# A change to a kernel

A Trainium2 kernel in raw Bass. Each change is traced through the code before it is run; then its result is given, and at the end why.

## The inputs

From the reference program:

~~~python
kernel_name = 'mk_flamingo_gated_d1_seqx_r4_4e4fe0'
~~~

The reference program's inputs, by name, type and shape:

~~~text
x: float32 [2, 1024, 256]
ctx_768: float32 [2, 64, 192]
g_xattn: float32 [1]
g_ffn: float32 [1]
L0_xattn_g_x: float32 [256]
L0_xattn_b_x: float32 [256]
L0_xattn_g_c: float32 [192]
L0_xattn_b_c: float32 [192]
L0_xattn_Wq: float32 [256, 1024]
L0_xattn_Wk: float32 [192, 1024]
L0_xattn_Wv: float32 [192, 1024]
L0_xattn_Wo: float32 [1024, 256]
L0_ffn_router_w: float32 [256, 8]
L0_ffn_router_b: float32 [8]
L0_ffn_w1: float32 [8, 256, 512]
L0_ffn_b1: float32 [8, 512]
L0_ffn_w2: float32 [8, 512, 256]
L0_ffn_b2: float32 [8, 256]
L0_ffn_sw1: float32 [2, 256, 512]
L0_ffn_sb1: float32 [2, 512]
L0_ffn_sw2: float32 [2, 512, 256]
L0_ffn_sb2: float32 [2, 256]
~~~

## The kernel

This version passes the check below. Parts that the changes do not touch are left out, as marked.

~~~python
import numpy as np
import concourse.bass as bass
from concourse import mybir
from contextlib import ExitStack
F32 = mybir.dt.float32
F32R = mybir.dt.float32r
I32 = mybir.dt.int32
U32 = mybir.dt.uint32
ALU = mybir.AluOpType
ACT = mybir.ActivationFunctionType
AX = mybir.AxisListType
P = 128
BATCH, SEQ, D = 2, 1024, 256
TOK = BATCH * SEQ
NT = TOK // P
TPB = SEQ // P
KD = D // P
H, DH, CTX, CDIM = 16, 64, 64, 192
NPAIR = H // 2
HJ = H * CTX
KC, CK = 2, CDIM // 2
E, S, HID = 8, 2, 512
HC = HID // P
SHC = S * HC
TOPK = 2
SLOT_TILES = TOK * TOPK // P + E - 1
SLOTS = SLOT_TILES * P
SUB = 256
TPS = SUB // P
NSUB = TOK // SUB
EARLY = 6
PAIRS = SHC // 2
# ... lines 33 to 36 left out
BIAS_ROWS = E + S
GROUPS = ((0, 4), (4, 8), (8, NT))
# ... lines 39 to 41 left out
COPIES = 3
GAP = 32
def build(nc, x, ctx, g_xattn, g_ffn, g_x, b_x, g_c, b_c, Wq, Wk, Wv, Wo,
          router_w, router_b, w1, b1, w2, b2, sw1, sb1, sw2, sb2, out):
    st = ExitStack()
    with st:
        def sb(name, shape, dt=F32):
            return st.enter_context(nc.sbuf_tensor(name, shape, dt))
        def sem(name):
            return st.enter_context(nc.semaphore(name))
        psum = st.enter_context(nc.psum_tensor("psum", [P, 8 * BANK], F32))
        bank = [psum[:, i * BANK:(i + 1) * BANK] for i in range(8)]
        x_slot = nc.dram_tensor("x_slot", [SLOTS, ROW], F32, kind="Internal").ap()
        y_tok = nc.dram_tensor("y_tok", [TOPK * TOK + SLOTS, D], F32, kind="Internal").ap()
        HT_WORDS, W_WORDS, SW_WORDS = SHC * SUB, E * HC * D, S * KD * HID
        AT_X = 0
        AT_COLS = AT_X + NT * D
        AT_Y = AT_COLS + 2 * KD * SUB
        AT_YT = AT_Y + NT * ROW
        AT_W = AT_YT + KD * TOK
        AT_SW = AT_W + 2 * W_WORDS
        AT_STEP = AT_SW + 4 * SW_WORDS
# ... lines 64 to 74 left out
        xs_all = at_words("xs_all", [P, NT, D], AT_X)
# ... lines 76 to 78 left out
        A = split("A", [P, BATCH, KD, HJ], AT_W, AT_W + A_WORDS)
        VW = split("VW", [P, BATCH, NPAIR, D], AT_W + 2 * A_WORDS, AT_W + 3 * A_WORDS)
        w1_raw = at_words("w1_raw", [P, E, KD, HID], AT_W)
        w1_s = split("w1", [P, E, KD, HID], AT_W + W_WORDS, AT_W)
        w2_raw = at_words("w2_raw", [P, E, HC, D], AT_W2)
        w2_s = split("w2", [P, E, HC, D], AT_W2_HI, AT_W2)
# ... lines 85 to 87 left out
        sw2_s = [v[:, SW_WORDS:].rearrange("p (m n) -> p m n", m=SHC) for v in sw_s]
# ... lines 89 to 92 left out
        def row_of(word, specs):
            got = []
            for name, shape, dt in specs:
                got.append(at_words(name, shape, word, dt))
                word += int(np.prod(shape[1:]))
                word = -(-word // 8) * 8
            return got, word
        (ctx_sb, cn, cnT, kbd, wqT), end = row_of(AT_W + 2 * A_WORDS, [
            ("ctx_sb", [P, CDIM], F32), ("cn", [P, CDIM], F32), ("cnT", [P, KC, P], F32),
            ("kbd", [P, NPAIR, BATCH, P], F32), ("wqT", [P, NPAIR, KD, P], F32)])
        assert end <= AT_W + 4 * A_WORDS
        (Eb0, Eb1, half_sum, zbuf, xn_raw, xn_hi, xn_lo, pt_hi, pt_lo, ybuf, yTb, vbd), scratch = row_of(AT_STEP, [
# ... lines 105 to 107 left out
            ("ybuf", [P, 2, D], F32), ("yTb", [P, 2, KD, P], F32), ("vbd", [P, NPAIR, BATCH, P], F32)])
        Eb = (Eb0, Eb1)
        NVEC, NCVEC = SHC + 2 * KD + E * HC, 2 * KC
# ... lines 111 to 117 stand in the diff
             ("iota_e_i", [P, E], I32), ("iota_tile_i", [P, NT], I32), ("iota_slot_i", [P, SLOT_TILES], I32),
             ("iota_e", [P, E], F32), ("iota_tile", [P, NT], F32), ("iota_slot", [P, SLOT_TILES], F32),
             ("oh", [P, TOPK, NT, E], F32), ("chosen", [P, NT, E], F32),
             ("run_t0", [P, PADT + NT, E], F32), ("run_t1", [P, PADT + NT, E], F32),
             ("run_e0", [P, PADE + E], F32), ("run_e1", [P, PADE + E], F32),
# ... lines 123 to 129 stand in the diff
        def shared_buffers(name, cols_at, stage_at):
            return (split(name + "_cols", [P, TPS, KD, P], cols_at, cols_at + KD * SUB),
                    at_words(name + "_stage", [P, 2, 2, SUB], stage_at),
                    split(name + "_hT", [P, SHC, SUB], stage_at + 4 * SUB, stage_at + 4 * SUB + HT_WORDS))
        early = shared_buffers("early", AT_COLS, AT_STEP)
        late = shared_buffers("late", AT_W + W_WORDS, AT_W + W_WORDS + 2 * KD * SUB)
        y_got = at_words("y_got", [P, TOPK, NT, D], AT_W)
        assert TOPK * NT * D <= W_WORDS and 2 * KD * SUB + 4 * SUB + 2 * HT_WORDS <= W_WORDS
        (xsl, xsT_hi, xsT_lo, hs, hr, hr_hi, hr_lo, ysl), end = row_of(AT_STEP, [
            ("xsl", [P, 2, ROW], F32), ("xsT_hi", [P, KD, P], F32R), ("xsT_lo", [P, KD, P], F32R),
            ("hs", [P, HID], F32), ("hr", [P, HC, P], F32), ("hr_hi", [P, 2, HC, P], F32R),
            ("hr_lo", [P, 2, HC, P], F32R), ("ysl", [P, 2, D], F32)])
        assert end <= AT_W2 and 2 * ROW <= 4 * SUB
        ident = sb("ident", [P, P])
# ... lines 144 to 151 left out
        bias_rows = sb("bias_rows", [COPIES * GAP, D], F32R)
        gate = sb("gate", [P, 2])
        tg = sb("tg", [P, 2])
# ... lines 155 to 168 stand in the diff
        emap = sb("emap", [P, SLOT_TILES], I32)
        dest = sb("dest", [P, SLOT_TILES], I32)
        spare = sb("spare", [P, SLOT_TILES], I32)
# ... lines 172 to 179 stand in the diff
        ld_x = [sem(f"ld_x{i}") for i in range(NX)]
        ld_sw, ld_w1, ld_w2 = (sem(n) for n in ("ld_sw", "ld_w1", "ld_w2"))
        consts, consts_a, counters, zeros_ready, zero_filled, rows_zeroed, b2_hi, b2_ready = (
# ... lines 183 to 202 left out
        sw_hi_ready, sw_ready, w1_hi_ready, w1_ready, w2_hi_ready, w2_dve, w2_pool = (
            sem(n) for n in ("sw_hi_ready", "sw_ready", "w1_hi_ready", "w1_ready", "w2_hi_ready", "w2_dve", "w2_pool"))
        route, chosen_ready, count_psum, dif_ready, ex_ready, pos_ready, routed_all = (
            sem(n) for n in ("route", "chosen_ready", "count_psum", "dif_ready", "ex_ready", "pos_ready", "routed_all"))
        cols_hi, cols_ready, comb_ready, ct_psum, bias_hi, cur_ready, sh_psum, sh_raw, sh_hi, sh_lo, acc_psum, acc_free = (
            sem(n) for n in ("cols_hi", "cols_ready", "comb_ready", "ct_psum", "bias_hi", "cur_ready", "sh_psum", "sh_raw",
                             "sh_hi", "sh_lo", "acc_psum", "acc_free"))
        second_choice, scattered = sem("second_choice"), sem("scattered")
# ... lines 211 to 216 left out
        bias_psum, bias_added = sem("bias_psum"), sem("bias_added")
# ... lines 218 to 224 left out
        def at(t):
            return bass.ds(t, 1)
        def peeled(t):
            return isinstance(t, int)
# ... lines 229 to 233 left out
        def attention(eng, step, before={}):
# ... lines 235 to 241 left out
            for i in range(LOOP1, STEPS.stop):
                if i in before:
                    before[i]()
                step(i, i % 2, lambda t: 0 <= t < NT, i)
# ... lines 246 to 267 stand in the diff
        IN_FLIGHT = 4
        assert (ROUTED1 - ROUTED0) % UNROLL == 0
        assert UNROLL % IN_FLIGHT == 0
        def experts(eng):
            regs = [eng.alloc_register(f"expert{n}") for n in range(IN_FLIGHT)]
# ... lines 273 to 280 stand in the diff
                    step(j * UNROLL + (u + ROUTED0), (u + ROUTED0) % 2, u + ROUTED0)
            for s in range(ROUTED1, SLOT_TILES):
                step(s, s % 2, s)
# ... lines 284 to 286 left out
        def _(sp):
# ... lines 288 to 291 left out
            sp.dma_start(xs_all[:, 0:n, :], x_rows[:, 0:n, :]).then_inc(ld_x[0], 16)
            sp.dma_start(wv_sb[0:CK], Wv.rearrange("(k p) n -> p k n", p=CK)).then_inc(ld_v, 16)
            for i in range(1, NX):
                sp.dma_start(xs_all[:, i * n:(i + 1) * n, :], x_rows[:, i * n:(i + 1) * n, :]).then_inc(ld_x[i], 16)
# ... lines 296 to 305 left out
            for n in range(COPIES):
                sp.dma_start(b2_rows[n * GAP:n * GAP + E, :], b2).then_inc(ld_b2, 16)
                sp.dma_start(b2_rows[n * GAP + E:n * GAP + BIAS_ROWS, :], sb2).then_inc(ld_b2, 16)
            sp.wait_ge(zeros_ready, 2)
            sp.dma_start(x_slot_tiles.rearrange("s p d -> p s d"),
                         zero_row[:, :].unsqueeze(1).broadcast_to([P, SLOT_TILES, ROW])).then_inc(zero_filled, 16)
            sp.wait_ge(o_psum, NT)
            sp.dma_start(w1_raw[:, :, :, :], w1.rearrange("e (k p) n -> p e k n", p=P)).then_inc(ld_w1, 16)
# ... lines 314 to 316 left out
            sp.dma_start(w2_raw[:, :, :, :], w2.rearrange("e (m p) n -> p e m n", p=P)).then_inc(ld_w2, 16)
            sp.wait_ge(scattered, 16 * TOPK * NT)
            sp.wait_ge(sh_lo, EARLY * PAIRS)
# ... lines 320 to 336 left out
            with sp.Fori(0, NT // TPS) as t:
                sp.wait_ge(out_ready, t * TPS + TPS)
                tiles = bass.ds(t * TPS, TPS)
                sp.dma_start(out_rows[:, tiles, :], xs_all[:, tiles, :]).then_inc(out_stored, 16)
            sp.wait_ge(out_stored, 16 * NT // TPS)
        @block.gpsimd
        def _(pool):
# ... lines 344 to 353 left out
            nc.gpsimd.tensor_scalar(vec[:, :], mvc[:, 1:2], EPS, None, ALU.add).then_inc(cve_ready, 1)
# ... lines 355 to 360 left out
            nc.gpsimd.iota(spare[:, :], [[P, SLOT_TILES]], base=TOPK * TOK, channel_multiplier=1).then_inc(counters, 1)
            nc.gpsimd.memset(comb_cur[:, :, :], 0.0).then_inc(counters, 1)
            nc.gpsimd.memset(zero_row[:, 0:D], 0.0).then_inc(zeros_ready, 1)
            nc.gpsimd.iota(zero_row[:, D:].bitcast(I32), [[1, 1]], base=TOPK * TOK + SLOTS, channel_multiplier=0
                           ).then_inc(zeros_ready, 1)
            def twice(group):
                first, end = GROUPS[group]
# ... lines 368 to 392 left out
            def step(i, par, has, fixed):
                q = 1 - par
                if has(i + 1):
                    pool.wait_ge(exp_ready, i + 2)
                    if fixed is None or i >= 0:
                        pool.wait_ge(sum_ready, i + 1)
                    nc.gpsimd.tensor_tensor(half_sum[:, :, :], Eb[q][:, :, 0:CTX // 2], Eb[q][:, :, CTX // 2:], ALU.add
                                            ).then_inc(half_ready, 1)
                if has(i - 1):
                    pool.wait_ge(mv2_ready, i)
                    nc.gpsimd.tensor_tensor(ve2[:, q:q + 1], mv2[:, q, 1:2], eps_col[:, :], ALU.add).then_inc(ve2_ready, 1)
                    pool.wait_ge(ve2_ready, i)
                    nc.gpsimd.tensor_tensor(r2[:, q:q + 1], ve2[:, q:q + 1], minus_half[:, 0:1], ALU.pow
                                            ).then_inc(r2_ready, 1)
                if has(i + 1):
                    pool.wait_ge(rcp_ready, i + 2)
                    for g in range(2):
                        heads = slice(g * H // 2, (g + 1) * H // 2)
                        nc.gpsimd.tensor_tensor(Eb[q][:, heads, :], Eb[q][:, heads, :],
                                                rinv[:, q, heads].unsqueeze(2).broadcast_to([P, H // 2, CTX]), ALU.mult
                                                ).then_inc(p_ready, 1)
                if has(i + 3):
                    pool.wait_ge(xn_hi_ready, i + 4)
                    nc.gpsimd.tensor_tensor(xn_lo[:, q, :, :], xn_raw[:, q, :, :], xn_hi[:, q, :, :].bitcast(F32),
                                            ALU.subtract).then_inc(xn_ready, 1)
                if fixed in SW_STEPS:
                    for n in SW_STEPS[fixed]:
                        piece = slice(n * SW_PIECE, (n + 1) * SW_PIECE)
                        pool.wait_ge(sw_hi_ready, n + 1)
                        nc.gpsimd.tensor_tensor(sw_s[1][:, piece], sw_raw[:, piece], sw_s[0][:, piece].bitcast(F32),
                                                ALU.subtract).then_inc(sw_ready, 1)
            (cols_h, cols_l), stage, (hT_h, hT_l) = early
            def columns_rest(c):
                pool.wait_ge(cols_hi, c + 1)
                nc.gpsimd.tensor_tensor(cols_l[:, :, :, :], yT[:, c * TPS:(c + 1) * TPS, :, :],
                                        cols_h[:, :, :, :].bitcast(F32), ALU.subtract).then_inc(cols_ready, 1)
# ... lines 429 to 456 left out
        def _(act):
# ... lines 458 to 473 left out
            def blocks(dst, n, src, scale):
                act.wait_ge(kv_psum, n + 1)
                g = n % 2
                src = src[:, :].rearrange("p (c b j) -> p c b j", c=NPAIR // 2, b=BATCH)
# ... lines 478 to 485 left out
            nc.scalar.activation(vec_col[:, :], bank[7][:, 0:NVEC], ACT.Copy).then_inc(vec_ready, 1)
# ... lines 487 to 494 left out
            def values_out():
                for n in range(2):
                    blocks(vbd, 2 + n, bank[V_BANKS[n]], 1.0)
                for n, (b, c) in enumerate(VW_ORDER):
                    act.wait_ge(vw_psum, n + 1)
                    nc.scalar.activation(VW[0][:, b, c:c + 2, :],
                                         bank[VW_BANKS[n % len(VW_BANKS)]].rearrange("p (c n) -> p c n", c=2),
                                         ACT.Copy).then_inc(vw_hi, 1)
                act.wait_ge(ld_gate, 32)
                nc.scalar.activation(tg[:, :], gate[:, :], ACT.Tanh).then_inc(tg_ready, 1)
            def step(i, par, has, fixed):
# ... lines 506 to 517 left out
                if has(i + 3):
# ... lines 519 to 526 left out
                    nc.scalar.activation(xn_hi[:, q, :, :], xn_raw[:, q, :, :], ACT.Copy).then_inc(xn_hi_ready, 1)
# ... lines 528 to 533 left out
                if has(i - 1):
# ... lines 535 to 537 left out
                    src = bank[7][:, 0:D].rearrange("p (k n) -> p k n", k=KD)
# ... lines 539 to 543 left out
                if fixed in SW_STEPS:
                    act.wait_ge(ld_sw, 32)
                    for n in SW_STEPS[fixed]:
                        piece = slice(n * SW_PIECE, (n + 1) * SW_PIECE)
                        nc.scalar.activation(sw_s[0][:, piece], sw_raw[:, piece], ACT.Copy).then_inc(sw_hi_ready, 1)
            def columns(c, buffers):
                nc.scalar.activation(buffers[0][0][:, :, :, :], yT[:, bass.ds(c * TPS, TPS), :, :], ACT.Copy
                                     ).then_inc(cols_hi, 1)
            def shared(c, buffers, pairs=range(PAIRS)):
                _, stage, (hT_h, _) = buffers
                for j in pairs:
                    act.wait_ge(sh_psum, c * PAIRS + (j + 1))
                    if not (peeled(c) and c * PAIRS + j < 2):
                        act.wait_ge(sh_lo, c * PAIRS + (j - 1))
                    for u in range(2):
                        last = nc.scalar.activation(stage[:, j % 2, u, :], bank[2 + j][:, u * SUB:(u + 1) * SUB], ACT.Gelu,
                                                    bias=sb1_col[:, 2 * j + u:2 * j + u + 1])
                    last.then_inc(sh_raw, 1)
                    act.wait_ge(sh_raw, c * PAIRS + (j + 1))
                    nc.scalar.activation(hT_h[:, 2 * j:2 * j + 2, :], stage[:, j % 2, :, :], ACT.Copy).then_inc(sh_hi, 1)
            def first_columns():
                act.wait_ge(yt_ready, TPS)
# ... lines 566 to 569 left out
            columns(1, early)
            act.wait_ge(dif_ready, 1)
# ... lines 572 to 599 stand in the diff
                                     ).then_inc(xt_hi, 1)
            def output(s, par):
# ... lines 602 to 604 left out
                nc.scalar.activation(ysl[:, par, :], bank[6 + par][:, 0:D], ACT.Copy).then_inc(ye_ready, 1)
            def step(s, par, *_):
                if not peeled(s) or s + 1 < SLOT_TILES:
                    turned(s + 1, 1 - par)
                else:
                    act.wait_ge(h_psum, SLOT_TILES)
                    columns(EARLY, late)
                if not peeled(s) or s >= 2:
                    output(s - 2, par)
                act.wait_ge(ht_psum, s + 1)
                act.wait_ge(b1_ready, s + 1)
                if not peeled(s) or s >= 1:
                    act.wait_ge(ht_lo, s)
                for m in range(HC):
                    last = nc.scalar.activation(hr[:, m, :], bank[4 + par][:, m * P:(m + 1) * P], ACT.Gelu,
                                                bias=b1_cur[:, par, m:m + 1])
                last.then_inc(ht_raw, 1)
# ... lines 622 to 628 stand in the diff
            for c in range(EARLY + 1, NSUB):
                columns(c, late)
                shared(c, late)
        @block.tensor
        def _(pe):
# ... lines 634 to 659 left out
            nc.tensor.transpose(bank[7][:, 0:NVEC], vec_rows[:, :], ident[0:NVEC, 0:NVEC]).then_inc(vec_psum, 1)
# ... lines 661 to 672 left out
            def values():
# ... lines 674 to 690 left out
                pe.wait_ge(ld_b2, (2 + 2 * COPIES) * 16)
            def step(i, par, has, fixed):
# ... lines 693 to 762 left out
            def hidden(c, buffers, pairs=range(PAIRS)):
                (cols_h, cols_l), _, _ = buffers
                pe.wait_ge(cols_ready, c + 1)
                for j in pairs:
                    if not peeled(c) or c >= 1:
                        pe.wait_ge(sh_raw, (c - 1) * PAIRS + (j + 1))
                    for u in range(2):
                        s, hc = (2 * j + u) // HC, (2 * j + u) % HC
                        n = 0
                        for w_part, x_part in ((sw1_s[0], cols_h), (sw1_s[1], cols_h), (sw1_s[0], cols_l)):
                            for k in range(KD):
                                last = nc.tensor.matmul(bank[2 + j][:, u * SUB:(u + 1) * SUB],
                                                        w_part[:, s, k, hc * P:(hc + 1) * P], x_part[:, :, k, :],
# ... lines 776 to 792 stand in the diff
                        for m in (2 * j, 2 * j + 1):
                            for w_part in w_parts:
                                last = nc.tensor.matmul(bank[6 + t][:, 0:D], h_part[:, m, t * P:(t + 1) * P], w_part[:, m, :],
                                                        start=start and m == 2 * j and w_part is w_parts[0],
                                                        stop=stop and m == 2 * j + 1)
# ... lines 798 to 813 stand in the diff
            attention(pe, step, {-2: fold, -1: values, NT: lambda: hidden_first(0), NT + 1: lambda: hidden_first(1)})
            project(0, early, with_bias=False)
            pe.wait_ge(chosen_ready, 1)
            chosen_flat = chosen[:, :, :].rearrange("p t e -> p (t e)")
            nc.tensor.matmul(bank[0][:, 0:P], before[:, :], chosen_flat, start=True, stop=True)
# ... lines 819 to 844 stand in the diff
                    pe.wait_ge(xt_lo, s - 1)
                for k in range(KD):
                    last = nc.tensor.transpose(bank[par][:, k * P:(k + 1) * P], xsl[:, par, k * P:(k + 1) * P], ident[:, :])
                last.then_inc(xt_psum, 1)
# ... lines 849 to 860 left out
            def step(s, par, u):
                pe.wait_ge(xt_lo, s + 1)
                if not peeled(s) or s >= 2:
                    pe.wait_ge(h_ready, s - 1)
                n, e = 0, expert(u)
                for x_part, w_part in ((xsT_hi, w1_s[0]), (xsT_hi, w1_s[1]), (xsT_lo, w1_s[0])):
                    for k in range(KD):
                        last = nc.tensor.matmul(bank[2 + par][:, :], x_part[:, k, :],
                                                w_part[:, at(e), k, :].rearrange("p e n -> p (e n)"),
                                                start=(n == 0), stop=(n == 3 * KD - 1))
                        n += 1
                last.then_inc(h_psum, 1)
                if not peeled(s) or s + 1 < SLOT_TILES:
                    fetch(s + 1, u + 1)
# ... lines 875 to 881 stand in the diff
                if not peeled(s) or s >= 2:
                    pe.wait_ge(ht_raw, s - 1)
# ... lines 884 to 891 stand in the diff
            fetch(0, 0)
            routed(pe, step)
# ... lines 894 to 896 left out
            hidden(EARLY, late, range(1, PAIRS))
            bias_columns(EARLY)
# ... lines 899 to 905 stand in the diff
            nc.vector.memset(b2_rows[:, :], 0.0).then_inc(rows_zeroed, 1)
            dve.wait_ge(ld_ctx, 16)
# ... lines 908 to 913 left out
            def statistics(first, end):
                for t in range(first, end):
                    if t % (NT // NX) == 0:
                        dve.wait_ge(ld_x[t // (NT // NX)], 16)
                    nc.vector.bn_stats(st1[:, t, :], xs_all[:, t, :]).then_inc(st1_ready, 1)
            def moments(first, end):
                for t in range(first, end):
                    dve.wait_ge(st1_ready, t + 1)
                    nc.vector.bn_aggr(mv1[:, t, :], st1[:, t, :]).then_inc(mv1_ready, 1)
            statistics(*GROUPS[0])
            moments(*GROUPS[0])
            for n in range(4):
                dve.wait_ge(wqt_psum, n + 1)
                src = bank[3 + n].rearrange("p (c k n) -> p c k n", c=2, k=KD)
                nc.vector.tensor_copy(wqT[:, n * 2:(n + 1) * 2, :, :], src).then_inc(wqt_ready, 1)
            dve.wait_ge(r1_ready, 1)
            def fold_rest():
                for n in range(8):
# ... lines 932 to 934 left out
                    part = [a[:, :, k, c * P:(c + 2) * P].rearrange("p b (c n) -> p c b n", c=2) for a in A]
                    nc.vector.tensor_tensor(part[1], bank[n % 4 + 1].rearrange("p (c b n) -> p c b n", c=2, b=BATCH),
                                            part[0].bitcast(F32), ALU.subtract).then_inc(fold_lo, 1)
                    statistics(GROUPS[1][0] + n, GROUPS[1][0] + n + 1)
                moments(*GROUPS[1])
            def values_rest():
                statistics(GROUPS[1][0] + 8, NT)
                moments(*GROUPS[2])
                for n, (b, c) in enumerate(VW_ORDER):
                    dve.wait_ge(vw_psum, n + 1)
                    dve.wait_ge(vw_hi, n + 1)
                    nc.vector.tensor_tensor(VW[1][:, b, c:c + 2, :],
                                            bank[VW_BANKS[n % len(VW_BANKS)]].rearrange("p (c n) -> p c n", c=2),
                                            VW[0][:, b, c:c + 2, :].bitcast(F32), ALU.subtract).then_inc(vw_lo, 1)
                dve.wait_ge(tg_ready, 1)
            def small_things():
                dve.wait_ge(ld_b2, (2 + 2 * COPIES) * 16)
                nc.vector.tensor_copy(bias_rows[:, :], b2_rows[:, :]).then_inc(b2_hi, 1)
# ... lines 953 to 956 left out
                nc.vector.tensor_scalar(half_tg[:, :], tg[:, 1:2], 1.0 / S, None, ALU.mult).then_inc(htg_ready, 1)
# ... lines 958 to 963 left out
            def step(i, par, has, fixed):
                q = 1 - par
                if has(i - 1):
                    dve.wait_ge(o_psum, i)
                    row = xs_all[:, at(i - 1), :].rearrange("p a d -> p (a d)")
# ... lines 969 to 972 left out
                    nc.vector.bn_stats(st2[:, q, :], row).then_inc(st2_ready, 1)
                if has(i + 4):
# ... lines 975 to 979 left out
                    nc.vector.tensor_scalar(zbuf[:, par, :], xs_all[:, at(t), :].rearrange("p a d -> p (a d)"),
                                            mv1[:, at(t), 0:1].rearrange("p a d -> p (a d)"), r1[:, at(t)],
                                            ALU.subtract, ALU.mult).then_inc(z_ready, 1)
# ... lines 983 to 986 left out
                if has(i):
                    dve.wait_ge(pt_psum, i * 2 + 2)
                    dve.wait_ge(pt_hi_ready, i + 1)
                    nc.vector.tensor_tensor(pt_lo[:, :, :], psum[:, 6 * BANK:8 * BANK].rearrange("p (c n) -> p c n", c=NPAIR),
                                            pt_hi[:, :, :].bitcast(F32), ALU.subtract).then_inc(pt_lo_ready, 1)
                if has(i + 1):
                    alone()
                    dve.wait_ge(half_ready, i + 2)
                    nc.vector.tensor_reduce(sm[:, q, :], half_sum[:, :, :], AX.X, ALU.add).then_inc(sum_ready, 1)
                    dve.wait_ge(sum_ready, i + 2)
                    nc.vector.reciprocal(rinv[:, q, :], sm[:, q, :]).then_inc(rcp_ready, 1)
                if has(i - 1):
# ... lines 999 to 1002 left out
                    row = xs_all[:, at(i - 1), :].rearrange("p a d -> p (a d)")
                    nc.vector.tensor_scalar(ybuf[:, q, :], row, mv2[:, q, 0:1], r2[:, q:q + 1], ALU.subtract, ALU.mult
                                            ).then_inc(y_ready, 1)
                if has(i + 2):
# ... lines 1007 to 1009 left out
                    nc.vector.tensor_reduce(mx[:, par, :], scores, AX.X, ALU.max).then_inc(max_ready, 1)
                if has(i - 2):
# ... lines 1012 to 1014 left out
                    nc.vector.tensor_tensor(lg[:, par, :], bank[0][:, 0:E], rb_bc[:, :], ALU.add).then_inc(l_ready, 1)
                    alone()
                    dve.wait_ge(l_ready, i - 1)
                    nc.vector.max(v8[:, par, :], lg[:, par, :]).then_inc(val_ready, 1)
                if has(i + 2):
# ... lines 1020 to 1022 left out
                    nc.vector.tensor_tensor(Eb[par][:, :, :], scores, mx[:, par, :].unsqueeze(2).broadcast_to([P, H, CTX]),
                                            ALU.subtract).then_inc(sub_ready, 1)
                if has(i - 2):
                    alone()
                    dve.wait_ge(val_ready, i - 1)
                    nc.vector.max_index(i8[:, par, :], v8[:, par, :], lg[:, par, :]).then_inc(idx_ready, 1)
            attention(dve, step, {-2: fold_rest, -1: values_rest, LOOP1: small_things})
            def columns_rest(c, buffers):
                cols_h, cols_l = buffers[0]
                dve.wait_ge(cols_hi, c + 1)
                nc.vector.tensor_tensor(cols_l[:, :, :, :], yT[:, bass.ds(c * TPS, TPS), :, :],
                                        cols_h[:, :, :, :].bitcast(F32), ALU.subtract).then_inc(cols_ready, 1)
            def hidden_rest(c, j, buffers):
                _, stage, (hT_h, hT_l) = buffers
                dve.wait_ge(sh_hi, c * PAIRS + (j + 1))
# ... lines 1038 to 1060 stand in the diff
                ins.then_inc(route, 1)
                dve.wait_ge(route, count[0])
            dve.wait_ge(top_kept, 2 * NT)
            dve.wait_ge(htg_ready, 4)
            nc.vector.tensor_tensor(dif[:, :], val[:, :, 1], val[:, :, 0], ALU.subtract).then_inc(dif_ready, 1)
# ... lines 1066 to 1068 left out
            nc.vector.tensor_tensor(chosen[:, :, :], oh[:, 0, :, :], oh[:, 1, :, :], ALU.add).then_inc(chosen_ready, 1)
# ... lines 1070 to 1116 left out
            link(nc.vector.tensor_tensor(place[:, :, :], ohp[:, 0, :, :], ohp[:, 1, :, :], ALU.add))
            nc.vector.tensor_scalar(comb[:, :, 0:E], place[:, :, :], float(S), None, ALU.mult).then_inc(routed_all, 1)
            dve.wait_ge(routed_all, 1)
# ... lines 1120 to 1164 stand in the diff
                nc.vector.tensor_tensor(xsT_lo[:, :, :], bank[par][:, 0:D].rearrange("p (k n) -> p k n", k=KD),
                                        xsT_hi[:, :, :].bitcast(F32), ALU.subtract).then_inc(xt_lo, 1)
            def hidden_left(s, par):
# ... lines 1168 to 1170 left out
            def step(s, par, u):
                if not peeled(s) or s >= 2:
                    dve.wait_ge(ht_raw, s - 1)
                nc.vector.tensor_copy(b1_cur[:, par, :], b1_col[:, bass.ds(expert(u) * HC, HC)]).then_inc(b1_ready, 1)
                dve.wait_ge(h_psum, s + 1)
                nc.vector.tensor_copy(hs[:, :], bank[2 + par][:, :]).then_inc(h_ready, 1)
                if not peeled(s) or s + 1 < SLOT_TILES:
                    fetch(s + 1, u + 1)
                    turned(s + 1, 1 - par)
                else:
# ... lines 1181 to 1193 stand in the diff
                    dve.wait_ge(y_loaded[t // GROUP_OUT], 16 * TOPK)
                dve.wait_ge(acc_free, min(t + 1, EARLY * TPS) + 2)
                row = xs_all[:, t, :]
                for k in range(TOPK):
                    if k:
                        dve.wait_ge(first_added, t + 1)
                    last = k == TOPK - 1 and t < LAST * TPS
                    nc.vector.scalar_tensor_tensor(row, y_got[:, k, t, :], wgt[:, k, t:t + 1], row, ALU.mult, ALU.add
                                                   ).then_inc(out_ready if last else first_added if not k else both_added, 1)
# ... lines 1203 to 1213 stand in the diff
                if c < LAST:
                    columns_rest(c + 1, late)
                    for t in range(GROUP_OUT):
                        add_routed(t)
                else:
                    for t in range(GROUP_OUT + PAIRS * PER_PAIR, NT):
                        add_routed(t)
                    dve.wait_ge(both_added, TPS)
# ... lines 1222 to 1241 left out
~~~

## The check

Each version is built for the chip and then run in the instruction-level simulator with its race detector on. The run must end, and the outputs must be finite and agree with the reference within bounds. A version can fail by a data race, a semaphore race, a deadlock, NaN or inf, wrong values, a read of memory that it has not written, or a refusal by the build. The simulator fills memory that was never written with NaN and refuses most reads of bytes that still belong to an earlier tile.

## Change 1, to the kernel above

~~~diff
--- before.py
+++ after.py
@@ -111,7 +111,7 @@
         PADT, PADE = NT // 2, E // 2
         (zero_row, vec_rows, cvec_rows, b2_rows, st1, ones, before, iota_e_i, iota_tile_i, iota_slot_i, iota_e, iota_tile, iota_slot,
          oh, chosen, run_t0, run_t1, run_e0, run_e1, full_tile, tiles_e, start_e, tot, place, picked, pos_f, passed,
-         emap_f, dif, ex, den), end = row_of(scratch, [
+         emap_f, dif, ex, den, mv1, ve1, ra, rq, rb, r1, mx, sm, rinv, lg, v8, i8), end = row_of(scratch, [
              ("zero_row", [P, ROW], F32), ("vec_rows", [NVEC, P], F32), ("cvec_rows", [NCVEC, CK], F32), ("b2_rows", [COPIES * GAP, D], F32),
              ("st1", [P, NT, 6], F32), ("ones", [P, P], F32),
              ("before", [P, P], F32),
@@ -123,7 +123,10 @@
              ("full_tile", [P, E, NT], F32), ("tiles_e", [P, E], F32), ("start_e", [P, E], F32),
              ("tot", [P, NT, E], F32), ("place", [P, NT, E], F32), ("picked", [P, TOPK, NT, E], F32),
              ("pos_f", [P, TOPK, NT], F32), ("passed", [P, SLOT_TILES, E - 1], F32), ("emap_f", [P, SLOT_TILES], F32),
-             ("dif", [P, NT], F32), ("ex", [P, NT], F32), ("den", [P, NT], F32)])
+             ("dif", [P, NT], F32), ("ex", [P, NT], F32), ("den", [P, NT], F32),
+             ("mv1", [P, NT, 2], F32), ("ve1", [P, NT], F32), ("ra", [P, NT], F32), ("rq", [P, NT], F32),
+             ("rb", [P, NT], F32), ("r1", [P, NT], F32), ("mx", [P, 2, H], F32), ("sm", [P, 2, H], F32),
+             ("rinv", [P, 2, H], F32), ("lg", [P, 2, E], F32), ("v8", [P, 2, 8], F32), ("i8", [P, 2, 8], U32)])
         assert AT_W2 <= scratch and end <= END, (scratch, end, END)
         run_t, run_e = (run_t0, run_t1), (run_e0, run_e1)
         ohp = picked
@@ -155,14 +158,8 @@
         half_tg = sb("half_tg", [P, 1])
         minus_half = sb("minus_half", [P, NT])
         eps_col, warm = sb("eps_col", [P, 1]), sb("warm", [P, 1])
-        mv1 = sb("mv1", [P, NT, 2])
-        ve1 = sb("ve1", [P, NT])
-        ra, rq, rb, r1 = (sb(n, [P, NT]) for n in ("ra", "rq", "rb", "r1"))
         stc, mvc, vec, rc = sb("stc", [P, 6]), sb("mvc", [P, 2]), sb("vec", [P, 1]), sb("rc", [P, 1])
         st2, mv2, ve2, r2 = sb("st2", [P, 2, 6]), sb("mv2", [P, 2, 2]), sb("ve2", [P, 2]), sb("r2", [P, 2])
-        mx, sm, rinv = sb("mx", [P, 2, H]), sb("sm", [P, 2, H]), sb("rinv", [P, 2, H])
-        lg = sb("lg", [P, 2, E])
-        v8, i8 = sb("v8", [P, 2, 8]), sb("i8", [P, 2, 8], U32)
         val = sb("val", [P, NT, TOPK])
         idx = sb("idx", [P, NT, TOPK])
         pos = sb("pos", [P, TOPK, NT], I32)
@@ -172,8 +169,8 @@
         prob = sb("prob", [P, TOPK, NT])
         wgt = sb("wgt", [P, TOPK, NT])
         comb = sb("comb", [P, NT, BIAS_ROWS])
-        comb_cur = sb("comb_cur", [P, TPS, COPIES * GAP])
-        bias_w = sb("bias_w", [COPIES * GAP, SUB], F32R)
+        comb_cur = sb("comb_cur", [P, 2, TPS, COPIES * GAP])
+        bias_w = sb("bias_w", [COPIES * GAP, 2, SUB], F32R)
         ld_ctx, ld_cvec, ld_k, ld_v, ld_q, ld_o, ld_small, ld_gate, ld_b2 = (
             sem(n) for n in ("ld_ctx", "ld_cvec", "ld_k", "ld_v", "ld_q", "ld_o", "ld_small", "ld_gate", "ld_b2"))
         NX = 4
@@ -246,22 +243,17 @@
         SW_PIECE = 2 * SW_WORDS // 8
         SW_STEPS = {-2: (0, 1, 2, 3), LOOP1: (4,), LOOP1 + 1: (5,), LOOP1 + 2: (6,), LOOP1 + 3: (7,)}
         SPLIT = 2
-        W1_FIRST, W1_PER = 2, (E - 2) // (EARLY - 2 - SPLIT)
-        W2_EARLY = range(5, 7)
+        W1_PER = 3
+        W1_REST = E - W1_PER * (EARLY - 2 - SPLIT)
+        W2_EARLY = (5, 6)
         W2_SPLIT = (*W2_EARLY, 7, 1, 2, 3, 4, 0)
-        W2_POOL, W2_DVE = (1, 3), (7, 2, 4, 0)
+        W2_POOL, W2_DVE = (5, 6, 1, 3), (7, 2, 4, 0)
+        W2_BESIDE = {1: 4, 2: 0}
         LATER = (0, 1)
+        DELAY = 3
         HALVES = (range(0, PAIRS // 2), range(PAIRS // 2, PAIRS))
         def turn_of(c):
-            if peeled(c) and c in LATER:
-                return EARLY - 1 - len(LATER) + c
-            return c if peeled(c) and c >= EARLY - 1 else c - len(LATER)
-        def shared_early(eng, step, last):
-            step(SPLIT, slice(0, W1_FIRST), None)
-            with eng.Fori(SPLIT + 1, EARLY - 1) as c:
-                n = c - (SPLIT + 1)
-                step(c, bass.ds(n * W1_PER + W1_FIRST, W1_PER), n)
-            last()
+            return c - len(LATER)
         ROUTED0 = 5
         ROUTED1 = SLOT_TILES - 2
         UNROLL = 4
@@ -273,8 +265,10 @@
             def fetch(s, u):
                 eng.load(regs[u % IN_FLIGHT], emap[0:1, at(s)])
             return (lambda u: eng.snap(regs[u % IN_FLIGHT], min_val=0, max_val=E - 1)), fetch
-        def routed(eng, step):
+        def routed(eng, step, before={}):
             for s in range(ROUTED0):
+                if s in before:
+                    before[s]()
                 step(s, s % 2, s)
             with eng.Fori(0, (ROUTED1 - ROUTED0) // UNROLL) as j:
                 for u in range(UNROLL):
@@ -572,28 +566,29 @@
             nc.scalar.activation(ex[:, :], dif[:, :], ACT.Exp).then_inc(ex_ready, 1)
             shared(1, early)
             columns(2, early)
-            def shared_step(c, experts1, n):
+            def w1_round(experts):
+                for e in experts:
+                    nc.scalar.activation(w1_s[0][:, at(e), :, :], w1_raw[:, at(e), :, :], ACT.Copy
+                                         ).then_inc(w1_hi_ready, 1)
+            def w2_round(e):
+                nc.scalar.activation(w2_s[0][:, e, :, :], w2_raw[:, e, :, :], ACT.Copy).then_inc(w2_hi_ready, 1)
+            act.wait_ge(ld_w1, 16)
+            with act.Fori(SPLIT, EARLY - 2) as c:
                 shared(c, early)
                 columns(c + 1, early)
-                act.wait_ge(ld_w1, 16)
-                nc.scalar.activation(w1_s[0][:, experts1, :, :], w1_raw[:, experts1, :, :], ACT.Copy
-                                     ).then_inc(w1_hi_ready, 1)
-                if n is not None:
-                    act.wait_ge(ld_w2, 16)
-                    act.wait_ge(cols_ready, c + 1)
-                    w2_round(at(n + W2_EARLY.start))
-            def w2_round(e):
-                nc.scalar.activation(w2_s[0][:, e, :, :], w2_raw[:, e, :, :], ACT.Copy).then_inc(w2_hi_ready, 1)
-            def last_early():
-                shared(EARLY - 1, early, HALVES[0])
-                act.wait_ge(cols_ready, EARLY)
-                act.wait_ge(scattered, 16 * TOPK * NT)
-                for e in W2_SPLIT[2:4]:
-                    w2_round(at(e))
-                shared(EARLY - 1, early, HALVES[1])
-                for e in W2_SPLIT[4:]:
-                    w2_round(at(e))
-            shared_early(act, shared_step, last_early)
+                w1_round((c - SPLIT) * W1_PER + n for n in range(W1_PER))
+            shared(EARLY - 2, early)
+            columns(EARLY - 1, early)
+            w1_round(range(E - W1_REST, E))
+            act.wait_ge(ld_w2, 16)
+            act.wait_ge(cols_ready, EARLY - 1)
+            for e in W2_EARLY:
+                w2_round(e)
+            shared(EARLY - 1, early)
+            act.wait_ge(cols_ready, EARLY)
+            act.wait_ge(scattered, 16 * TOPK * NT)
+            for e in (7, 1, 2):
+                w2_round(e)
             def turned(s, par):
                 act.wait_ge(xt_psum, s + 1)
                 nc.scalar.activation(xsT_hi[:, :, :], bank[par][:, 0:D].rearrange("p (k n) -> p k n", k=KD), ACT.Copy
@@ -622,7 +617,8 @@
                 act.wait_ge(ht_raw, s + 1)
                 nc.scalar.activation(hr_hi[:, par, :, :], hr[:, :, :], ACT.Copy).then_inc(ht_hi, 1)
             turned(0, 0)
-            routed(act, step)
+            w2_round(3)
+            routed(act, step, {s: lambda e=e: w2_round(e) for s, e in W2_BESIDE.items()})
             for s in (SLOT_TILES - 2, SLOT_TILES - 1):
                 output(s, s % 2)
             shared(EARLY, late)
@@ -776,17 +772,20 @@
                                                         start=(n == 0), stop=(n == 3 * KD - 1))
                                 n += 1
                     last.then_inc(sh_psum, 1)
-            def bias_columns(c):
+            def bias_columns(c, steps=1):
                 pe.wait_ge(comb_ready, turn_of(c) + 1)
+                for n in range(steps):
+                    for t in range(TPS):
+                        last = nc.tensor.transpose(bank[0][0:COPIES * GAP, n * SUB + t * P:n * SUB + (t + 1) * P],
+                                                   comb_cur[:, n, t, :], ident[:, :])
+                last.then_inc(ct_psum, 1)
+            def later_biases(c):
+                pe.wait_ge(cur_ready, turn_of(c) + 1)
+                pe.wait_ge(bias_added, (c - DELAY) * TPS)
                 for t in range(TPS):
-                    last = nc.tensor.transpose(bank[0][0:COPIES * GAP, t * P:(t + 1) * P], comb_cur[:, t, :], ident[:, :])
-                last.then_inc(ct_psum, 1)
-            def bias_products(c, start, done):
-                pe.wait_ge(cur_ready, turn_of(c) + 1)
-                for t in range(TPS):
-                    nc.tensor.matmul(bank[6 + t][:, 0:D], bias_w[:, t * P:(t + 1) * P], bias_rows[:, :], start=start, stop=True
-                                     ).then_inc(done, 1)
-            def project(c, buffers, with_bias=True):
+                    nc.tensor.matmul(bank[1][:, t * D:(t + 1) * D], bias_w[:, 1, t * P:(t + 1) * P], bias_rows[:, :],
+                                     start=True, stop=True).then_inc(bias_psum, 1)
+            def project(c, buffers, with_bias=True, middle=None):
                 _, _, (hT_h, hT_l) = buffers
                 def products(j, h_part, w_parts, start=False, stop=False):
                     for t in range(TPS):
@@ -798,16 +797,21 @@
                         if stop:
                             last.then_inc(acc_psum, 1)
                 pe.wait_ge(acc_free, c * TPS + TPS)
+                if with_bias:
+                    pe.wait_ge(cur_ready, turn_of(c) + 1)
+                    for t in range(TPS):
+                        nc.tensor.matmul(bank[6 + t][:, 0:D], bias_w[:, 0, t * P:(t + 1) * P], bias_rows[:, :],
+                                         start=True, stop=False)
                 for j in range(PAIRS):
                     pe.wait_ge(sh_hi, c * PAIRS + (j + 1))
-                    products(j, hT_h, sw2_s, start=(j == 0))
+                    products(j, hT_h, sw2_s, start=(j == 0 and not with_bias))
+                    if j == PAIRS - 1 and middle:
+                        middle()
                     if j >= 1:
                         pe.wait_ge(sh_lo, c * PAIRS + j)
                         products(j - 1, hT_l, sw2_s[0:1])
                 pe.wait_ge(sh_lo, c * PAIRS + PAIRS)
-                products(PAIRS - 1, hT_l, sw2_s[0:1], stop=not with_bias)
-                if with_bias:
-                    bias_products(c, False, acc_psum)
+                products(PAIRS - 1, hT_l, sw2_s[0:1], stop=True)
             def hidden_first(half):
                 pe.wait_ge(sw_ready, 8)
                 hidden(0, early, HALVES[half])
@@ -819,26 +823,17 @@
             nc.tensor.matmul(bank[1][:, 0:P], ones[:, :], chosen_flat, start=True, stop=True).then_inc(count_psum, 1)
             hidden(1, early)
             project(1, early, with_bias=False)
-            def shared_step(c, *_, buffers=early):
+            def shared_step(c, buffers, with_later=False, middle=None):
                 hidden(c, buffers, HALVES[0])
-                bias_columns(c)
+                bias_columns(c, 2 if with_later else 1)
                 hidden(c, buffers, HALVES[1])
-                project(c, buffers)
-            def last_early():
-                c = EARLY - 1
-                bias_columns(LATER[0])
-                hidden(c, early, HALVES[0])
-                pe.wait_ge(acc_free, c * TPS + TPS)
-                bias_products(LATER[0], True, bias_psum)
-                bias_columns(LATER[1])
-                hidden(c, early, HALVES[1])
-                pe.wait_ge(bias_added, TPS)
-                bias_products(LATER[1], True, bias_psum)
-                bias_columns(c)
-                pe.wait_ge(bias_added, 2 * TPS)
-                project(c, early)
+                if with_later:
+                    later_biases(c)
+                project(c, buffers, middle=middle)
             pe.wait_ge(b2_ready, 1)
-            shared_early(pe, shared_step, last_early)
+            shared_step(SPLIT, early)
+            with pe.Fori(DELAY, DELAY + len(LATER)) as c:
+                shared_step(c, early, with_later=True)
             def turn(s, par):
                 pe.wait_ge(xsl_loaded[par], tiles_before(s, par) + 16)
                 if not peeled(s) or s >= 2:
@@ -875,7 +870,7 @@
                     turn(s + 1, 1 - par)
                 if not peeled(s) or s >= 2:
                     if peeled(s) and s == 2:
-                        pe.wait_ge(w2_dve, len(W2_EARLY) + len(W2_DVE))
+                        pe.wait_ge(w2_dve, len(W2_DVE))
                         pe.wait_ge(w2_pool, len(W2_POOL))
                     give(s - 2, par, u - 2)
                 pe.wait_ge(h_ready, s + 1)
@@ -884,8 +879,8 @@
                 for m in range(HC):
                     last = nc.tensor.transpose(bank[4 + par][:, m * P:(m + 1) * P], hs[:, m * P:(m + 1) * P], ident[:, :])
                 last.then_inc(ht_psum, 1)
-            turn(0, 0)
-            pe.wait_ge(w1_ready, EARLY - 1 - SPLIT)
+            shared_step(EARLY - 1, early, middle=lambda: turn(0, 0))
+            pe.wait_ge(w1_ready, E)
             pe.wait_ge(sh_raw, EARLY * PAIRS)
             pe.wait_ge(acc_free, EARLY * TPS + 2)
             expert, fetch = experts(pe)
@@ -899,7 +894,7 @@
             pe.wait_ge(ye_ready, SLOT_TILES)
             project(EARLY, late)
             for c in range(EARLY + 1, NSUB):
-                shared_step(c, buffers=late)
+                shared_step(c, late)
         @block.vector
         def _(dve):
             dve.sem_inc(acc_free, 2)
@@ -1038,23 +1033,30 @@
                 pair = slice(2 * j, 2 * j + 2)
                 nc.vector.tensor_tensor(hT_l[:, pair, :], stage[:, j % 2, :, :], hT_h[:, pair, :].bitcast(F32),
                                         ALU.subtract).then_inc(sh_lo, 1)
-            def bias_weights(c):
-                nc.vector.tensor_copy(
-                    comb_cur[:, :, :].rearrange("p t (n e) -> p t n e", n=COPIES)[:, :, :, 0:BIAS_ROWS],
-                    comb[:, bass.ds(c * TPS, TPS), :].unsqueeze(2).broadcast_to([P, TPS, COPIES, BIAS_ROWS])
-                    ).then_inc(comb_ready, 1)
-            def bias_split(c):
+            def bias_weights(c, with_later=False):
+                for n, b in enumerate((c, c - DELAY) if with_later else (c,)):
+                    last = nc.vector.tensor_copy(
+                        comb_cur[:, n, :, :].rearrange("p t (n e) -> p t n e", n=COPIES)[:, :, :, 0:BIAS_ROWS],
+                        comb[:, bass.ds(b * TPS, TPS), :].unsqueeze(2).broadcast_to([P, TPS, COPIES, BIAS_ROWS]))
+                last.then_inc(comb_ready, 1)
+            def bias_split(c, steps=1):
                 dve.wait_ge(ct_psum, turn_of(c) + 1)
-                nc.vector.tensor_copy(bias_w[:, :], bank[0][0:COPIES * GAP, 0:SUB]).then_inc(bias_hi, 1)
+                src = bank[0][:, 0:steps * SUB].rearrange("p (n t) -> p n t", n=steps)
+                nc.vector.tensor_copy(bias_w[:, 0:steps, :], src[0:COPIES * GAP]).then_inc(bias_hi, 1)
                 dve.wait_ge(bias_hi, turn_of(c) + 1)
-                r = slice(GAP, 2 * GAP)
-                nc.vector.tensor_tensor(bias_w[r, :], bank[0][r, 0:SUB], bias_w[r, :].bitcast(F32), ALU.subtract
-                                        ).then_inc(cur_ready, 1)
-            def add_shared(c, t, done, there=acc_psum):
-                dve.wait_ge(there, c * TPS + (t + 1))
+                part = bias_w[GAP:2 * GAP, 0:steps, :]
+                nc.vector.tensor_tensor(part, src[GAP:2 * GAP], part.bitcast(F32), ALU.subtract).then_inc(cur_ready, 1)
+            def add_shared(c, t, done):
+                dve.wait_ge(acc_psum, c * TPS + (t + 1))
                 row = xs_all[:, at(c * TPS + t), :].rearrange("p a d -> p (a d)")
                 nc.vector.scalar_tensor_tensor(row, bank[6 + t][:, 0:D], half_tg[:, 0:1], row, ALU.mult, ALU.add
                                                ).then_inc(done, 1)
+            def add_later(c):
+                for t in range(TPS):
+                    dve.wait_ge(bias_psum, (c - DELAY) * TPS + (t + 1))
+                    row = xs_all[:, at((c - DELAY) * TPS + t), :].rearrange("p a d -> p (a d)")
+                    nc.vector.scalar_tensor_tensor(row, bank[1][:, t * D:(t + 1) * D], half_tg[:, 0:1], row, ALU.mult,
+                                                   ALU.add).then_inc(bias_added, 1)
             count = [0]
             def link(ins):
                 count[0] += 1
@@ -1120,45 +1122,40 @@
             for t in range(TPS):
                 add_shared(1, t, acc_free)
             def w2_rest(e):
+                dve.wait_ge(w2_hi_ready, W2_SPLIT.index(e) + 1)
                 nc.vector.tensor_tensor(w2_s[1][:, e, :, :], w2_raw[:, e, :, :], w2_s[0][:, e, :, :].bitcast(F32),
                                         ALU.subtract).then_inc(w2_dve, 1)
-            def shared_step(c, experts1, n):
-                bias_weights(c)
+            def hidden_rests(c, buffers, with_later=False):
                 for j in range(PAIRS):
-                    hidden_rest(c, j, early)
+                    hidden_rest(c, j, buffers)
                     if j == 1:
-                        bias_split(c)
-                columns_rest(c + 1, early)
-                dve.wait_ge(w1_hi_ready, 1 if n is None else n + 2)
-                nc.vector.tensor_tensor(w1_s[1][:, experts1, :, :], w1_raw[:, experts1, :, :],
-                                        w1_s[0][:, experts1, :, :].bitcast(F32), ALU.subtract).then_inc(w1_ready, 1)
+                        bias_split(c, 2 if with_later else 1)
+                if with_later:
+                    add_later(c)
+            def w1_rests(experts, before):
+                for n, e in enumerate(experts):
+                    dve.wait_ge(w1_hi_ready, before + (n + 1))
+                    nc.vector.tensor_tensor(w1_s[1][:, at(e), :, :], w1_raw[:, at(e), :, :],
+                                            w1_s[0][:, at(e), :, :].bitcast(F32), ALU.subtract).then_inc(w1_ready, 1)
+            def add_step(c):
                 for t in range(TPS):
                     add_shared(c, t, acc_free)
-                if n is not None:
-                    dve.wait_ge(w2_hi_ready, n + 1)
-                    w2_rest(at(n + W2_EARLY.start))
-            def last_early():
-                c = EARLY - 1
-                bias_weights(LATER[0])
-                bias_split(LATER[0])
-                bias_weights(LATER[1])
-                for j in HALVES[0]:
-                    hidden_rest(c, j, early)
-                for t in range(TPS):
-                    add_shared(LATER[0], t, bias_added, bias_psum)
-                bias_split(LATER[1])
-                bias_weights(c)
-                for j in HALVES[1]:
-                    hidden_rest(c, j, early)
-                for t in range(TPS):
-                    add_shared(LATER[1], t, bias_added, bias_psum)
-                bias_split(c)
-                for e in W2_DVE[:-1]:
-                    dve.wait_ge(w2_hi_ready, W2_SPLIT.index(e) + 1)
-                    w2_rest(at(e))
-                for t in range(TPS):
-                    add_shared(c, t, acc_free)
-            shared_early(dve, shared_step, last_early)
+            bias_weights(SPLIT)
+            hidden_rests(SPLIT, early)
+            columns_rest(SPLIT + 1, early)
+            with dve.Fori(DELAY, DELAY + len(LATER)) as c:
+                bias_weights(c, with_later=True)
+                first = (c - DELAY) * W1_PER
+                w1_rests([first + n for n in range(W1_PER)], first)
+                add_step(c - 1)
+                hidden_rests(c, early, with_later=True)
+                columns_rest(c + 1, early)
+            bias_weights(EARLY - 1)
+            w1_rests(range(E - W1_REST, E), E - W1_REST)
+            add_step(EARLY - 2)
+            hidden_rests(EARLY - 1, early)
+            bias_weights(EARLY)
+            w2_rest(7)
             def turned(s, par):
                 dve.wait_ge(xt_hi, s + 1)
                 nc.vector.tensor_tensor(dest[:, at(s)], xsl[:, par, D:].bitcast(I32), spare[:, at(s)], ALU.min)
@@ -1181,13 +1178,12 @@
                     columns_rest(EARLY, late)
                 if not peeled(s) or s >= 1:
                     hidden_left(s - 1, 1 - par)
-            turned(0, 0)
-            for e in W2_DVE[-1:]:
-                dve.wait_ge(w2_hi_ready, W2_SPLIT.index(e) + 1)
-                w2_rest(at(e))
             expert, fetch = experts(dve)
             fetch(0, 0)
-            routed(dve, step)
+            turned(0, 0)
+            add_step(EARLY - 1)
+            w2_rest(2)
+            routed(dve, step, {s: lambda e=e: w2_rest(e) for s, e in W2_BESIDE.items()})
             hidden_left(SLOT_TILES - 1, (SLOT_TILES - 1) % 2)
             def add_routed(t):
                 if t % GROUP_OUT == 0:
@@ -1203,11 +1199,12 @@
             LAST = NSUB - 1
             PER_PAIR = 2
             for c in range(EARLY, NSUB):
-                bias_weights(c)
                 for j in range(PAIRS):
                     hidden_rest(c, j, late)
                     if j == 1:
                         bias_split(c)
+                        if c < LAST:
+                            bias_weights(c + 1)
                     if c == LAST:
                         for t in range(GROUP_OUT + j * PER_PAIR, GROUP_OUT + (j + 1) * PER_PAIR):
                             add_routed(t)
~~~

### Trace

1. The diff, in order.
- Twelve small statistics buffers (mv1 ... i8) move from their own tensors into the row at `scratch`.
- `comb_cur` and `bias_w` gain a dimension of 2.
- The w1 and w2 split constants change. `turn_of` becomes `c - 2`, `DELAY = 3`, and `routed` takes `before`.
- ScalarE: w1 is split three experts per trip, and the w2 order is 5,6 / 7,1,2 / 3 / 4 / 0.
- TensorE: `bias_columns(c, steps)` writes bank 0 up to column 512. `later_biases` writes bank 1. `project` starts with the bias matmul, and `turn(0, 0)` moves inside project(5).
- VectorE: `bias_weights`, `bias_split`, `add_later`, `w1_rests` and `add_step` follow, and bias_weights(c+1) moves ahead.

2. Moved buffers. They take 32 + 5*16 + 3*32 + 3*16 = 256 words, 1 KiB. The growth is comb_cur 768 B and bias_w 1024 B. END is left out, so no total can be formed. Does the w2 load overwrite them while live? The wait before that load is left out. `v8` and `i8` are consumed before `top_kept` lets routing start, and routing itself uses row neighbours such as `pos_f`. No printed line shows an early overwrite.

3. Is comb_cur zeroed in full? `memset(comb_cur[:, :, :], 0.0)` gives three indices for four dims. The passing code also indexes short, with `wv_sb[0:CK]`, so the last dim is taken whole. Both halves are written before the transposes read them.

4. Comb and bias counts. turn_of(2..7) = 0..5. comb_ready rises at bias_weights(2), (3), (4), (5), (6) and (7), giving 1..6, and PE waits for 1..6. bias_split gives bias_hi and cur_ready once per c. The copy into `comb_cur` for c+1 comes after the split's wait on ct_psum for c, so the transposes have read the old data. bias_w is rewritten only after ct_psum of c, and those transposes follow project(c-1) in TensorE order. These counts hold.

5. Accumulator counts. Project(c) waits for acc_free 2c+2: 6 for c=2, 8 for c=3 after add_step(2), and 12 for c=5 after add_step(4). acc_psum rises twice per project, through `stop=True`. The bias matmul has start=True on bank 6+t, and every product then has start=False. Accumulation is sound.

6. w1. ScalarE at c=2 gives w1_hi_ready 1..3, at c=3 gives 4..6, then 7 and 8. VectorE at c=3 waits for 1..3, at c=4 for 4..6, then 6+1 and 6+2. w1_ready ends at 8 = E. Could the two wait on each other? VectorE's w1_rests at c=4 need ScalarE past shared(3), whose sh_lo values come from hidden_rests(3), already issued. No cycle.

7. w2. The increments come in the order 5,6,7,1,2,3,4,0, which are the W2_SPLIT positions. PE at s=2 wants w2_dve 4 and w2_pool 4. Expert 0 is split before ScalarE's step 2, and of PE's steps that split needs only those up to step 1, and VectorE subtracts it before its own step 2. GpSimd's lines for it are left out, but its last expert 3 needs w2_hi_ready 6, given before routed. No cycle appears in the printed lines.

8. turn(0, 0) in the middle of project(5). It waits for xsl_loaded, and SP waits for sh_lo 24. That comes from hidden_rests(5), which needs sh_hi and ct_psum 4, both before this point. Bank 0 was read before cur_ready 4, which project has waited for. Do xsT_hi and xsT_lo overwrite live data? They sit just behind xsl, near the end of the stage, and possibly reach the start of hT_h. All hT_h products are issued before `middle()`, and the Trainium skill's tensor page says matmuls complete in program order. The remaining products read hT_l of pairs 2 and 3, far above. Closed.

9. add_later rows. At c=3 it takes tiles 0,1, and at c=4 tiles 2,3. Their earlier writes by add_shared(0) and (1) signalled acc_free up to 6, which PE waited for in project(2) before it gave bias_psum. The read-modify-write is ordered. Late in the kernel, PE waits for acc_free 14, from VectorE instructions behind add_later.

10. Bank 1. TensorE:
`nc.tensor.matmul(bank[1][:, t * D:(t + 1) * D], ...).then_inc(bias_psum, 1)`, for t = 0, 1.
With D = 256, t=0 takes columns 0..255 and t=1 columns 256..511 of the same bank, over all 128 partitions. At c=3 bias_psum becomes 1 after t=0 and 2 after t=1. VectorE in add_later for t=0 waits for `(c - DELAY) * TPS + (t + 1)` = 1 and reads bank[1][:, 0:256]. Is the t=1 matmul ordered against this read?
- The wait is met by t=0 alone, so nothing in it covers t=1.
- VectorE's preceding waits are sh_hi 16 and ct_psum 2, both from work before later_biases.
- TensorE's wait between the two matmuls: none. The `bias_added` wait stands before both, at 0 for c=3 and 2 for c=4.
So a TensorE write and a VectorE read of one bank and the same quadrants are unordered. The skill's PSUM page says this pair collides even on disjoint columns, and asks for a semaphore guard by bank. The removed code put t in banks 6 and 7, where the same per-t increment was harmless. At c=4 the values are 3 and 4, with the same gap.

11. How likely is overlap in time? VectorE reaches add_later only after ScalarE's Gelu and copy of pair 3 and its own subtraction, while TensorE can issue both small matmuls directly after pair 3. The overlap is therefore unlikely on a usual schedule, but no semaphore excludes it. A detector that judges order reports it; one that compares only bytes, or only times, would not.

12. Other bank 1 uses. The WAR at c=4 is closed by bias_added 2. turn(1, 1) comes after acc_free 14. The count matmul's readers finish before comb is made. The two start=True writes clear bits only, and nothing accumulates there.

13. Weighing. Counts, lifetimes and cycles close on the printed lines. The one gap is the bank 1 pair of step 10, a possible PSUM bank conflict at the first trip of the c loop. The forecast is a data race report, with real room for a pass because the columns are disjoint and the timing keeps them apart.

Verdict before the run: it fails with a data race (chance of passing: 47 in 100).

### Result

The version failed with a data race.

~~~text
PsumBankConflict: PSUM bank conflict (core 0): DVE READ(psum) and the earlier PE WRITE(psum) both use PSUM bank 1, partitions 0-31, and nothing orders them: the earlier instruction is PE instruction #1232 and engine DVE is only synchronized with PE instructions through #1231.
Prior Instruction I-2964 :  PE Matmult out=[dt.float32@psum_set+768:[[4096, 128], [1, 256]]] in=[dt.float32r@bias_rows_set:[[256, 96], [1, 256]], dt.float32r@bias_w_set+384:[[512, 96], [1, 128]]] start_tensor_calc=True stop_tensor_calc=True tile_size=(128, 128) tile_position=(0, 0)  update:S[bias_psum]++1
Current Instruction I-5167 : DVE TensorScalarPtr out=[dt.float32@xs_all_49_set:R[DVE_tmp_5165][[4096, 128], [1, 256]]] in=[dt.float32@psum_set+512:[[4096, 128], [1, 256]], dt.float32@half_tg_set:[[1, 128], [1, 1]], dt.float32@xs_all_49_set:R[DVE_tmp_5165][[4096, 128], [1, 256]]] op0=AluOpType.mult reverse0=False op1=AluOpType.add reverse1=False apply_transpose=False is_tensor_scalar_addr=False is_scalar_tensor_tensor=True is_tensor_tensor_scan=False negate_second_output=False  update:S[bias_added]++1
~~~

## Trying a fix

Step 10 found this: PE instruction #1232 is the `t = 1` bias matmul into bank 1, and DVE's `t = 0` read in `add_later` is synchronized only through #1231. The repair makes the first read wait for both increments of `bias_psum`.

~~~diff
--- before.py
+++ after.py
@@ -1053,6 +1053,6 @@
                                                ).then_inc(done, 1)
             def add_later(c):
+                dve.wait_ge(bias_psum, (c - DELAY) * TPS + TPS)
                 for t in range(TPS):
-                    dve.wait_ge(bias_psum, (c - DELAY) * TPS + (t + 1))
                     row = xs_all[:, at((c - DELAY) * TPS + t), :].rearrange("p a d -> p (a d)")
                     nc.vector.scalar_tensor_tensor(row, bank[1][:, t * D:(t + 1) * D], half_tg[:, 0:1], row, ALU.mult,
~~~

DVE now waits for `bias_psum` 2 and then 4, so both matmuls into bank 1 are complete before either read. PE issues the two without waiting on DVE between them, so no cycle arises, and `bias_added` 2 still guards the next trip. No count or space changes. The remaining risk is a later fault that the first one hid, in the moved buffers, in Pool's left-out lines or around `turn(0, 0)`. Chance of passing: 81 in 100.

The patched version passed the check.

The run confirms that waiting for both bank 1 matmuls cures the fault; the patched version was not run on a chip. It gives up only the overlap of VectorE's first read with the second matmul, which is the unsafe overlap itself. The first increment of each pair in `later_biases` no longer releases a read by itself. No other printed place shows the same slip. The change is otherwise kept.

## Why change 1 failed

The rule comes from the Trainium skill's PSUM page: two engines must be ordered per bank and quadrant, not per address. Before the change each t had its own bank, `bank[6 + t]`, so an increment per t covered the whole bank that was read. The hazard is real on a chip too: that page measured wrong data and status 1004 at disjoint columns. It needs overlap in time, and neither version was run on a chip.

The trace in hindsight. Step 10 decided it and holds: the right pair, bank, columns and missing order. The wait value and the trip c=3 are read from the code, and the passing run bears out that the wait was one matmul short. Step 11's doubt is settled for the checker: it judges order and whole banks, so disjoint columns gave no escape. How often the accesses would overlap on a chip stays open.

Steps 2, 7 and 12 rested partly on left-out lines: the space total and the readers of the moved buffers, GpSimd's share of w2, and the readers of the count matmul. The patched version keeps all of these, as well as `turn(0, 0)` in the middle of `project`, and it passed the simulator's check.

To carry over. When per-tile results that had a PSUM bank each are packed into one bank on the same quadrants, check that each read is ordered against every matmul into that bank, not only against the one that writes the columns it reads. Either the reader waits for the matmul, or the matmul waits for the read.
